# A change to a kernel

A Trainium2 kernel in raw Bass. Each change is traced through the code before it is run; then its result is given, and at the end why.

## The inputs

From the reference program:

~~~python
kernel_name = 'mk_flamingo_gated_d4_seqx_r8_6d53f1'
~~~

The reference program's inputs, by name, type and shape:

~~~text
x: float32 [16, 256, 128]
ctx_1024: float32 [16, 64, 128]
mask_Bx1xSxS2_ik1: int32 [16, 1, 256, 64]
g_xattn: float32 [4]
g_ffn: float32 [4]
L0_xattn_WQ: float32 [16, 128, 64]
L0_xattn_WK: float32 [16, 128, 64]
L0_xattn_WV: float32 [16, 128, 64]
L0_xattn_WO: float32 [1024, 128]
L0_ffn_weight: float32 [128, 128]
L0_ffn_bias: float32 [128]
L0_ffn_delta_w: float32 [128, 4]
L0_ffn_delta_act: float32 [1]
L1_xattn_Wv: float32 [8, 8]
L1_xattn_Wk: float32 [8, 8]
L1_xattn_Wq: float32 [8, 8]
L1_ffn_proj: float32 [128, 16]
L1_ffn_C1: float32 [16, 64]
L1_ffn_Win1: float32 [129, 64]
L1_ffn_Wout1: float32 [512, 64]
L1_ffn_C2: float32 [16, 64]
L1_ffn_Win2: float32 [513, 64]
L1_ffn_Wout2: float32 [128, 64]
L2_xattn_w_sim: float32 [384]
L2_xattn_b_sim: float32 [1]
L2_xattn_W_qv: float32 [512, 128]
L2_xattn_b_qv: float32 [128]
L2_ffn_input_ids: int32 [2, 64]
L2_ffn_gate_w: float32 [16, 128]
L2_ffn_gate_b: float32 [16]
L2_ffn_w13: float32 [16, 128, 128]
L2_ffn_w2: float32 [16, 128, 64]
L2_ffn_w13_s: float32 [128, 128]
L2_ffn_w2_s: float32 [128, 64]
L3_xattn_Wq: float32 [128, 128]
L3_xattn_bq: float32 [128]
L3_xattn_Wk: float32 [128, 128]
L3_xattn_bk: float32 [128]
L3_xattn_Wv: float32 [128, 128]
L3_xattn_bv: float32 [128]
L3_xattn_Wp: float32 [128, 128]
L3_xattn_bp: float32 [128]
L3_ffn_Wg: float32 [128, 8]
L3_ffn_W_in: float32 [8, 128, 512]
L3_ffn_W_out: float32 [8, 256, 128]
~~~

## The kernel

This version passes the check below. Parts that the changes do not touch are left out, as marked.

~~~python
import concourse.bass as bass
from concourse import mybir
from contextlib import ExitStack
class Steps:
    def __init__(self, eng, sem):
        self.eng, self.sem, self.n, self.base = eng, sem, 0, 0
    def __call__(self, ins):
        ins.then_inc(self.sem, 1)
        self.n += 1
        self.eng.wait_ge(self.sem, self.base + self.n)
    def loop(self, start, end, per, body):
        before = self.n
        with self.eng.Fori(start, end) as i:
# ... lines 14 to 17 left out
def flamingo_stack(nc, A, out):
    f32, bf16, i32, u32 = mybir.dt.float32, mybir.dt.bfloat16, mybir.dt.int32, mybir.dt.uint32
    ALU, ACT, AX = mybir.AluOpType, mybir.ActivationFunctionType, mybir.AxisListType
    MUL, ADD, SUB, MAX, MIN = ALU.mult, ALU.add, ALU.subtract, ALU.max, ALU.min
    ds = bass.ds
    B, S, D, T = 16, 256, 128, 64
    NT = B * S // 128
    H, HD = 16, D // 16
    TPG = 4
    NG = NT // TPG
    BPG = TPG * 128 // S
    GW = TPG * 128
    HT = H * T
# ... lines 31 to 34 left out
    NE3, F3, TOP3 = 8, 256, 2
    CAP3 = -(-TOP3 * B * S * 5 // (4 * NE3))
    ROUND = 1.5 * 2 ** 22
    ctx = ExitStack()
    with ctx:
# ... lines 40 to 48 left out
        big_a, big_b = sb("big_a", [128, B * HT]), sb("big_b", [128, B * HT])
# ... lines 50 to 54 left out
        xnT = sb("xnT", [128, 2, GW])
# ... lines 56 to 88 left out
        psum = ctx.enter_context(nc.psum_tensor("bank", [128, 8 * 512], f32))
        bank = [psum[:, 512 * i:512 * (i + 1)] for i in range(8)]
# ... lines 91 to 119 left out
        class Front:
            def __init__(self):
                self.xn, self.xT, self.xT_evac = sem("front_xn"), sem("front_xT"), sem("front_xT_evac")
                self.lg, self.lg_evac = sem("front_lg"), sem("front_lg_evac")
                self.lgT, self.lgT_evac = sem("front_lgT"), sem("front_lgT_evac")
        att_sems, narrow = Att(), Narrow()
        front_sems = Front()
# ... lines 127 to 132 left out
        ent_z, ent_root, ent_delta, ent_sqrt, routed = (sem("ent_z"), sem("ent_root"), sem("ent_delta"),
                                                       sem("ent_sqrt"), sem("routed"))
# ... lines 135 to 141 left out
        e = type("L2Experts", (), {name: sem(f"e_{name}") for name in (
            "c4", "cT", "cT_evac", "h", "silu", "act", "o", "o_read", "routed")})
        k3 = type("L3Experts", (), {name: sem(f"k_{name}") for name in (
            "h", "gelu", "act", "o", "acc", "p", "oh", "prefix", "max", "exp", "routed")})
        dma_w = [sem(f"dma_late{n}") for n in range(4)]
        COL_W1, COL_W3, COL_W2, COL_IN1, COL_IN2, COL_BQ, COL_BK, COL_BSIM = range(8)
        ROW_L0, ROW_QV, ROW_P = range(3)
        region = [NT * 128]
        def late(parts, *shape):
            n = 1
            for k in shape:
                n *= k
            start, region[0] = region[0], region[0] + n
            v = big_b[0:parts, start:start + n]
            names = " ".join("abc"[:len(shape)])
            return v.rearrange(f"p ({names}) -> p {names}", **dict(zip("abc", shape))) if len(shape) > 1 else v
        def scratch(store, at, parts, *shape):
            n = 1
            for k in shape:
                n *= k
            v = store[0:parts, at:at + n]
            names = " ".join("abc"[:len(shape)])
            return v.rearrange(f"p ({names}) -> p {names}", **dict(zip("abc", shape))) if len(shape) > 1 else v
        ctxN = scratch(big_a, 10240, T, B, D)
        xnT_all = big_b[:, 0:NT * 128]
        proj1, win1, wout1T = late(128, E1), late(128, 2, R1), late(128, 2, 128)
        win2, wout2T, cc = late(128, 4, R1), late(128, D), late(48, 2, R1)
        wqv = late(128, 4, D)
        gatewT, w13, w2T = late(128, NE2), late(128, 2, (NE2 + 2) * F2), late(128, NE2 // 2 + 1, D)
        wg3, w_in3, w_out3 = late(128, NE3), late(128, NE3, 2 * F3), late(128, 2 * NE3, D)
        late_loads = [[(proj1, A["proj1"]), (win2, A["win2"])],
                      [(wqv, A["wqv"]), (ctxN, A["ctxN"])],
                      [(gatewT, A["gatewT"]), (w13, A["w13"]), (w2T, A["w2T"])],
                      [(wg3, A["wg3"]), (w_in3, A["w_in3"]), (w_out3, A["w_out3"])]]
        for half in range(2):
            rows_h = slice(64 * half, 64 * half + 64)
            late_loads[0] += [(win1[:, half], A["win1"]), (wout2T[rows_h], A["wout2T"]),
                              (wout1T[rows_h], A["wout1T"].rearrange("r (u h d) -> r u h d", u=2, h=2)[:, :, half]),
                              (cc[0:E1, half], A["c1"]), (cc[32:32 + E1, half], A["c2"])]
        p4, p4T, prT = scratch(big_a, 0, 128, TPG, T), scratch(big_a, 512, T, GW), scratch(big_a, 1024, 128, GW)
        m1, rs4, wt, hc = (scratch(big_a, 1536, 128, NT), scratch(big_a, 1568, 128, 2, TPG), scratch(big_a, 1584, 128, 2, 2),
                           scratch(big_a, 1600, 128, 2))
        ew, mrow, wb = scratch(big_a, 1664, 2, S), scratch(big_a, 1920, 2, 4), scratch(big_a, 2048, 128, 2, D)
        u2, g2, rb = scratch(att, 0, T, B, D), scratch(att, 2048, 128, B * T), scratch(att, 3072, 1, B * T)
        mx8, ix8f = scratch(big_a, 4352, 128, NT, 8), scratch(big_a, 4864, 128, NT, 8)
        ix8 = big_a[:, 4608:4864].bitcast(u32).rearrange("p (t k) -> p t k", k=8)
        comb3 = att[:, 0:768].bitcast(bf16).rearrange("p (t k) -> p t k", t=NT)
        c4 = att[:, 768:1024].bitcast(bf16).rearrange("p (j k) -> p j k", j=TPG)
        cT = att[0:3 * NE2, 1024:1280].bitcast(bf16)
        sg, act2 = scratch(att, 1280, 128, 2, GW), scratch(att, 2304, 128, 2, GW)
        pr, idx2, val2 = scratch(big_a, 0, 128, NT, NE3), scratch(big_a, 768, 128, 2, NT), scratch(big_a, 832, 128, 2, NT)
        onehot_b = big_a[:, 896:1152].bitcast(bf16)
# ... lines 194 to 200 stand in the diff
        qT = att[:, 2 * HT + 512:2 * HT + 1024].rearrange("p (n s) -> p n s", n=2)
        oF = att[:, 2 * HT:2 * HT + 512].rearrange("p (c s) -> p c s", c=2)
        vz = vals[:, 0:4, :].rearrange("p a d -> p (a d)").rearrange("p (n k e) -> p n k e", n=2, k=8)
        keys_mid = att[:, 0:B * T]
        zs, z, ztmp, s1, s2, et1, et2, scan0 = (scratch(big_a, 512 * k, 128, NT, E1) for k in range(8))
        small = scratch(big_a, 4096, 128, 8, NT)
        a4, aT = scratch(big_a, 4352, 128, TPG, 128), scratch(big_a, 4864, 48, GW)
        g1s, g2s, z1s, z2s = (scratch(big_a, 5376 + 512 * k, 128, GW) for k in range(4))
        hT = scratch(big_a, 8192, 128, 4, GW)
        block = ctx.enter_context(nc.Block())
        w0 = big_b[:, 0:4 * 16 * 128].rearrange("p (w h d) -> p w h d", w=4, h=H)
        wqT, wkT, wvT, wo = (w0[0:64, k] for k in range(4))
        wqkT = big_b[:, 4 * 2048:5 * 2048].rearrange("p (h d) -> p h d", h=H)
        g0 = big_a[:, :].rearrange("p (b n) -> p b n", b=B)
        g1, g3 = (store[:, 0:B * HT // 2].rearrange("p (b n) -> p b n", b=B) for store in (big_b, big_a))
        @block.sync
        def _(sp):
            for dst, src in ((wkT, "wkT0"), (wqT, "wqT0")):
                sp.dma_start(dst, A[src]).then_inc(dma_wqk, 16)
            for dst, src in ((wvT, "wvT0"), (wo, "wo0")):
                sp.dma_start(dst, A[src]).then_inc(dma_wvo, 16)
            sp.dma_start(ctxT[:, :], A["ctxT"]).then_inc(dma_ctx, 16)
            for dst, src in ((head_of, "head_of"), (tg, "gates"), (ident, "ident"), (identb, "identb"), (spread3, "spread3"),
                             (tri, "tri"), (onesb, "onesb"), (causal, "causal")):
                sp.dma_start(dst[:, :], A[src]).then_inc(dma_const, 16)
            for half in range(2):
                sp.dma_start(negI[64 * half:64 * half + 64, :], A["negI"][:, 0:HT // 2]).then_inc(dma_const, 16)
            for r in range(4):
                for part in range(2):
                    at = 32 * r + 4 * part
                    sp.dma_start(sel[at:at + 4, :], A["spread3"][0:4, 0:4 * T]).then_inc(dma_const, 16)
            sp.dma_start(x[:, :, :], A["x"]).then_inc(dma_x, 16)
            sp.dma_start(wblk[:, :, :], A["blk1"]).then_inc(dma_blk, 16)
            for k, (dst, src) in enumerate(((deltas, "deltas"), (kconst, "kconst"), (rows, "rows"), (colb, "colb"),
                                            (gateb, "gateb"), (vbias3, "vbias3"), (wq0, "wq0"), (wp3, "wp3"))):
                sp.dma_start(dst[:], A[src]).then_inc(dma_late, 16)
            sp.dma_start(pbias3[:, :], A["rows"][:, ROW_P, :].broadcast_to([128, D])).then_inc(dma_bias, 16)
            sp.wait_ge(layer_done, 1)
            for half in range(2):
                sp.dma_start(mask_int[64 * half:64 * half + 64, :].rearrange("p (b s) -> p b s", b=B),
                             A["mask"]).then_inc(dma_mask, 16)
            sp.wait_ge(layer_done, 3)
            for n, loads in enumerate(late_loads):
                for dst, src in loads:
                    sp.dma_start(dst, src).then_inc(dma_w[n], 16)
            sp.dma_start(wblk[:, :, :], A["blk3"]).then_inc(dma_blk, 16)
            with sp.Fori(0, NG) as g:
                sp.wait_ge(k3.acc, NE3 * g + NE3)
                sp.dma_start(out[:, ds(TPG * g, TPG), :], x[:, ds(TPG * g, TPG), :]).then_inc(dma_out, 16)
            sp.wait_ge(dma_out, 16 * NG)
        @block.tensor
        def _(pe):
# ... lines 253 to 269 left out
            def attention0(s, G):
# ... lines 271 to 357 left out
                with pe.Fori(1, B - 2) as b:
# ... lines 359 to 505 left out
            def quantised_ffn():
# ... lines 507 to 527 left out
                with pe.Fori(1, NG - 1) as g:
                    turn(g)
                turn(NG - 1, last=True)
            def front(call, w, n_out):
                s = front_sems
# ... lines 533 to 538 left out
                def pair(u, first=False, last=False):
                    for q in range(2):
                        g = 2 * u + q
                        pe.wait_ge(s.xT_evac, NG * call + g + 1)
                        nc.tensor.matmul(bank[2 + q][0:n_out, :], w, xnT_all[:, ds(g * GW, GW)],
# ... lines 544 to 546 left out
                    for q in range(2):
                        ng = NG * call + 2 * u + q
                        pe.wait_ge(s.lgT_evac, ng + 1)
                        if not first:
                            pe.wait_ge(s.lg_evac, ng - 1)
# ... lines 552 to 558 left out
                with pe.Fori(1, NG // 2 - 1) as u:
                    pair(u)
                pair(NG // 2 - 1, last=True)
            def mumoe():
# ... lines 563 to 567 left out
                def rank1(g):
                    nc.tensor.matmul(bank[3][:, :], win1.rearrange("p k r -> p (k r)"), xnT_all[:, ds(g * GW, GW)],
# ... lines 570 to 618 left out
                with pe.Fori(2, NG - 1) as g:
# ... lines 620 to 718 left out
            def experts2():
# ... lines 720 to 726 left out
                def up(q, g, c, first=False):
                    r = (q * NC + c) % 2
                    if not (first and c < 2):
                        pe.wait_ge(e.act, NC * g + c - 1)
                    for k in range(2):
                        mm = nc.tensor.matmul(bank[3 * r + k][:, :], w13[:, k, c * 128:(c + 1) * 128],
                                              xnT_all[:, ds(g * GW, GW)], start=True, stop=True)
                    if c < NC - 1:
                        if c == 0:
                            pe.wait_ge(e.cT_evac, g + 1)
                        mm = nc.tensor.matmul(bank[3 * r + 2][:, :], spread3[:, c * 128:(c + 1) * 128], cT,
                                              start=True, stop=True)
                    mm.then_inc(e.h, 1)
                def down(q, g, c, first=False):
                    r, w = (q * NC + c) % 2, 128 if c < NC - 1 else F2
                    pe.wait_ge(e.act, NC * g + c + 1)
                    if c == 0 and not first:
                        pe.wait_ge(e.o_read, g)
                    for j in range(TPG):
                        mm = nc.tensor.matmul(bank[6][:, j * 128:(j + 1) * 128], act2[0:w, r, j * 128:(j + 1) * 128],
                                              w2T[0:w, c], start=(c == 0 and j == 0), stop=(c == NC - 1 and j == TPG - 1))
                    if c == NC - 1:
                        mm.then_inc(e.o, 1)
                def turn(q, g, first=False, last=False):
                    up(q, g, 0, first)
                    if not first:
                        down(1 - q, g - 1, NC - 1)
                    for c in range(1, NC):
                        up(q, g, c, first)
                        down(q, g, c - 1, first)
                        if c == NC - 2 and not last:
                            gate_transposes(g + 1)
                gate_transposes(0)
                turn(0, 0, first=True)
                turn(1, 1)
                with pe.Fori(1, NG // 2 - 1) as u:
                    turn(0, 2 * u)
                    turn(1, 2 * u + 1)
                turn(0, NG - 2)
                turn(1, NG - 1, last=True)
                down(1, NG - 1, NC - 1)
            def experts3():
                def prefix_sums():
                    pe.wait_ge(k3.oh, 1)
                    nc.tensor.matmul(bank[6][:, :], tri[:, :], onehot_b, start=True, stop=True)
                    nc.tensor.matmul(bank[7][:, :], onesb[:, :], onehot_b, start=True, stop=True).then_inc(k3.prefix, 1)
                def turn(g, first=False):
                    tokens = xnT_all[:, ds(g * GW, GW)]
                    def up(ex):
                        for f in range(2):
                            n = 2 * ex + f
                            r = n % 3
                            if n >= 3:
                                pe.wait_ge(k3.act, 2 * NE3 * g + n - 2)
                            elif not first:
                                pe.wait_ge(k3.act, 2 * NE3 * g - (0, 2, 1)[n])
                            for k in range(2):
                                c = k * F3 + f * 128
                                mm = nc.tensor.matmul(bank[2 * r + k][:, :], w_in3[:, ex, c:c + 128], tokens,
                                                      start=True, stop=True)
                            mm.then_inc(k3.h, 1)
                    def down(ex):
                        pe.wait_ge(k3.act, 2 * NE3 * g + 2 * ex + 2)
                        if not (first and ex < 2):
                            pe.wait_ge(k3.acc, NE3 * g + ex - 1)
# ... lines 792 to 807 stand in the diff
                with pe.Fori(1, NG) as g:
                    turn(g)
            fold_layer0()
            pe.wait_ge(dma_const, 18 * 16)
            pe.wait_ge(kernel0_evac, 8 + 2 * H)
            layer1_keys()
            pe.wait_ge(keys_evac, 4)
            attention0(att_sems, g0)
            pe.wait_ge(layer_done, 1)
            quantised_ffn()
            pe.wait_ge(layer_done, 2)
            pe.wait_ge(g_built, B)
            pe.wait_ge(mask_done, 1)
            narrow_attention(1, narrow, g1)
            pe.wait_ge(layer_done, 3)
            pe.wait_ge(dma_w[0], 12 * 16)
            front(0, proj1, E1)
            similarity_tables()
            mumoe()
            pe.wait_ge(layer_done, 4)
            similarity_attention()
            pe.wait_ge(layer_done, 5)
            pe.wait_ge(dma_blk, 32)
            layer3_keys()
            pe.wait_ge(dma_w[2], 3 * 16)
            pe.wait_ge(keys_evac, 6)
            front(1, gatewT, NE2)
            experts2()
            pe.wait_ge(layer_done, 6)
            pe.wait_ge(g_built, 2 * B)
            narrow_attention(3, narrow, g3)
            pe.wait_ge(layer_done, 7)
            pe.wait_ge(dma_w[3], 3 * 16)
            front(2, wg3, NE3)
            experts3()
        @block.scalar
        def _(act):
            step = Steps(act, act_step)
            def fold_weights():
                for n in range(0, 8, 2):
                    act.wait_ge(kernel0_mm, n + 1)
                    act.wait_ge(kernel0_evac, n)
                    src = bank[n][:, :]
                    if n < 4:
                        nc.scalar.copy(wqkT[:, 4 * n:4 * n + 4], src.rearrange("p (h d) -> p h d", h=4)).then_inc(kernel0_evac, 1)
                    else:
                        m = 2 * (n - 4)
                        for par in range(2):
                            cp = nc.scalar.copy(wvo[:, par, m:m + 2],
                                                src.rearrange("p (c q d) -> p c q d", c=2, q=2)[:, :, par])
                        cp.then_inc(kernel0_evac, 1)
            def layer0_keys():
                for n in range(0, 2 * H, 2):
                    act.wait_ge(kernel0_mm, 8 + n + 1)
                    act.wait_ge(kernel0_evac, 8 + n)
                    nc.scalar.copy(g0[:, 8 * (n % 2):8 * (n % 2) + 8, (n // 2) * T:(n // 2 + 1) * T],
                                   bank[n % 8][:, :].rearrange("p (b t) -> p b t", b=8)).then_inc(kernel0_evac, 1)
            def attention0(s):
                scale = 64 ** -0.5
                def feature_evac(b):
                    act.wait_ge(s.xT, b + 1)
                    nc.scalar.copy(xnT[:, 0, 0:S], bank[6][:, 0:S]).then_inc(s.xT_evac, 1)
                def maxima_evac(b):
                    act.wait_ge(s.nmT, b + 1)
                    nc.scalar.copy(nsplitT[:, :, :], bank[6][0:2 * H, 256:384].bitcast(bf16)
# ... lines 873 to 879 left out
                def evacuations(b, ahead=2):
                    nc.scalar.activation(warm[:, 0:1], tg[0:1, 0:1], ACT.Exp)
                    for r in range(2):
                        act.wait_ge(s.v, 2 * b + r + 1)
                        nc.scalar.copy(vals[:, 4 * r:4 * r + 4], bank[4 + r][:, :].rearrange("p (c d) -> p c d", c=4)) \
                            .then_inc(s.v_evac, 1)
                    for k in range(4):
# ... lines 887 to 889 left out
                        nc.scalar.copy(probsT[:, k // 2, (k % 2) * 512:(k % 2 + 1) * 512], bank[4 + k % 2][:, :]) \
# ... lines 891 to 900 left out
                with act.Fori(1, B - 2) as b:
# ... lines 902 to 906 left out
            def narrow_attention(L, s, scale):
                wide, t0 = L == 3, 0 if L == 1 else B
                def feature_evac(b):
                    act.wait_ge(s.xT, t0 + b + 1)
                    nc.scalar.copy(xnT[:, b % 2, 0:S], bank[6][:, 0:S]).then_inc(s.xT_evac, 1)
# ... lines 912 to 915 left out
                def maxima_evac(b):
                    act.wait_ge(s.nmT, t0 + b + 1)
                    nc.scalar.copy(msplitT[:, :], bank[4][:, 0:128].bitcast(bf16)).then_inc(s.nmT_evac, 1)
# ... lines 919 to 923 left out
                def output_evac(b):
                    act.wait_ge(s.o, t0 + b + 1)
                    nc.scalar.copy(oF.rearrange("p c s -> p (c s)"), bank[7]).then_inc(s.o_evac, 1)
                def turned_evac(b):
                    act.wait_ge(s.yT, b + 1)
                    nc.scalar.copy(xnT[:, 0, S:2 * S], bank[6][:, S:2 * S]).then_inc(s.yT_evac, 1)
# ... lines 930 to 947 left out
            def layer1_keys():
                for n in range(4):
                    act.wait_ge(keys_mm, n + 1)
                    nc.scalar.copy((keys_mid if n < 2 else khat)[:, (n % 2) * 512:(n % 2 + 1) * 512],
# ... lines 952 to 955 left out
            def quantised_ffn():
                act.wait_ge(wq_T, 1)
                nc.scalar.copy(wq0T[:, :], bank[2][:, 0:128]).then_inc(wq_evac, 1)
                with act.Fori(0, NG) as g:
                    act.wait_ge(q_xT, g + 1)
                    nc.scalar.copy(xnT[:, 0], bank[0][:, :]).then_inc(q_xT_evac, 1)
            def front(call, n_out):
                s = front_sems
                def features(u):
                    for q in range(2):
                        g = 2 * u + q
                        act.wait_ge(s.xT, NG * call + g + 1)
                        nc.scalar.copy(xnT_all[:, ds(g * GW, GW)], bank[q][:, :]).then_inc(s.xT_evac, 1)
                def pair(u, last=False):
                    for q in range(2):
                        act.wait_ge(s.lgT, NG * call + 2 * u + q + 1)
                        nc.scalar.copy(lgT[0:n_out, q], bank[2 + q][0:n_out, :]).then_inc(s.lgT_evac, 1)
                    if not last:
                        features(u + 1)
                    for q in range(2):
                        g = 2 * u + q
                        act.wait_ge(s.lg, NG * call + g + 1)
                        nc.scalar.copy(lg[:, ds(TPG * g, TPG), 0:n_out],
                                       bank[4 + q][:, 0:TPG * n_out].rearrange("p (j e) -> p j e", j=TPG)) \
                            .then_inc(s.lg_evac, 1)
                features(0)
                with act.Fori(0, NG // 2 - 1) as u:
                    pair(u)
                pair(NG // 2 - 1, last=True)
            def mumoe():
                def gate_evac(g):
                    act.wait_ge(r_aT, g + 1)
                    nc.scalar.copy(aT, bank[0][0:48, :]).then_inc(r_aT_evac, 1)
                def rank_gates(g, k):
                    act.wait_ge(r_g, g + 1)
                    nc.scalar.copy((g1s, g2s)[k], bank[1 + k][:, :]).then_inc(r_g_evac, 1)
# ... lines 992 to 999 left out
                def turn(g, first=False, last=False):
                    for c in range(4):
                        act.wait_ge(r_h, 2 * g + c // 2 + 1)
                        nc.scalar.activation(hT[:, c], bank[4 + c % 2][:, :], ACT.Gelu).then_inc(r_h_evac, 1)
# ... lines 1004 to 1013 left out
                gate_evac(0)
                rank_gates(0, 0)
                logit_roots(1)
                turn(0, first=True)
                turn(1)
                delta_roots(1)
                with act.Fori(2, NG - 1) as g:
                    turn(g)
                turn(NG - 1, last=True)
            def similarity_tables():
                for n in range(2):
                    act.wait_ge(m.rb, n + 1)
                    nc.scalar.activation(rb[:, n * 512:(n + 1) * 512], bank[6 + n][0:1, :], ACT.Identity,
                                         bias=colb[0:1, COL_BSIM:COL_BSIM + 1]).then_inc(m.rb_evac, 1)
                for n in range(4):
                    act.wait_ge(m.u, n + 1)
                    nc.scalar.copy(u2[:, 4 * n:4 * n + 4], bank[n][0:T, :].rearrange("p (b d) -> p b d", b=4)) \
                        .then_inc(m.u_evac, 1)
            def similarity_attention():
                def feature_evac(g):
                    act.wait_ge(m.xT, g + 1)
                    nc.scalar.copy(xnT[:, g % 2], bank[0][:, :]).then_inc(m.xT_evac, 1)
                feature_evac(0)
                for g in range(NG):
                    act.wait_ge(m.sub, g + 1)
                    nc.scalar.activation(p4, p4, ACT.Exp).then_inc(m.exp, 1)
                    act.wait_ge(m.peak, g + 1)
                    nc.scalar.activation(ew, bank[6][0:2, 0:S], ACT.Exp, bias=mrow[:, 0:1],
                                         accum_out=mrow[:, 1:2]).then_inc(m.ew, 1)
                    act.wait_ge(m.pT, g + 1)
                    nc.scalar.copy(p4T, bank[2][0:T, :]).then_inc(m.pT_evac, 1)
                    if g + 1 < NG:
                        feature_evac(g + 1)
            def experts2():
                NC = NE2 // 2 + 1
                def gate_evac(g):
                    act.wait_ge(e.cT, g + 1)
                    nc.scalar.copy(cT, bank[7][0:3 * NE2, 0:256].bitcast(bf16)).then_inc(e.cT_evac, 1)
                def turn(q, g, last=False):
                    for c in range(NC):
                        r, w = (q * NC + c) % 2, 128 if c < NC - 1 else F2
                        act.wait_ge(e.h, NC * g + c + 1)
                        nc.scalar.activation(sg[0:w, r], bank[3 * r][0:w, :], ACT.Silu).then_inc(e.silu, 1)
                        if c == NC - 2 and not last:
                            gate_evac(g + 1)
                gate_evac(0)
                with act.Fori(0, NG // 2 - 1) as u:
                    turn(0, 2 * u)
                    turn(1, 2 * u + 1)
# ... lines 1063 to 1069 stand in the diff
            def ln_roots(n):
                if n > 0:
                    nc.scalar.activation(warm[:, n:n + 1], ones[0:1, 0:1], ACT.Sqrt)
                act.wait_ge(ln_var, n + 1)
                nc.scalar.activation(rstd[:, :], lnt[:, 3], ACT.Sqrt).then_inc(ln_root, 1)
            fold_weights()
            act.wait_ge(dma_const, 18 * 16)
            nc.scalar.activation(tg[:, :], tg[:, :], ACT.Tanh).then_inc(gates_done, 1)
            act.wait_ge(dma_late, 8 * 16)
            exp2_deltas()
            layer0_keys()
            ln_roots(0)
            layer1_keys()
            attention0(att_sems)
            act.wait_ge(layer_done, 1)
            ln_roots(1)
            quantised_ffn()
            act.wait_ge(layer_done, 2)
            ln_roots(2)
            narrow_attention(1, narrow, D ** -0.5)
            act.wait_ge(layer_done, 3)
            ln_roots(3)
            front(0, E1)
            similarity_tables()
            mumoe()
            act.wait_ge(layer_done, 4)
            ln_roots(4)
            similarity_attention()
            act.wait_ge(layer_done, 5)
            ln_roots(5)
            for n in range(2):
                act.wait_ge(keys_mm, 4 + n + 1)
                nc.scalar.activation(khat[:, n * 512:(n + 1) * 512], bank[n][:, :], ACT.Identity,
                                     bias=colb[:, COL_BK:COL_BK + 1]).then_inc(keys_evac, 1)
            front(1, NE2)
            act.wait_ge(front_sems.lg_evac, 2 * NG)
            nc.scalar.activation(lg[:, :, :], lg[:, :, :], ACT.Sigmoid).then_inc(scores2_ready, 1)
            experts2()
            act.wait_ge(layer_done, 6)
            ln_roots(6)
            narrow_attention(3, narrow, HD ** -0.5)
            act.wait_ge(layer_done, 7)
            ln_roots(7)
            front(2, NE3)
            act.wait_ge(k3.max, 1)
            nc.scalar.activation(pr, pr, ACT.Exp).then_inc(k3.exp, 1)
            experts3()
        @block.gpsimd
        def _(pool):
            step = Steps(pool, pool_step)
            def spread_keys(G):
                with pool.Fori(0, B) as b:
# ... lines 1122 to 1138 left out
                                                ADD).then_inc(biased, 1)
            def quantised_ffn():
                with pool.Fori(0, NG) as g:
                    pool.wait_ge(q_rounded, g + 1)
                    blocks = [xn[:, k].rearrange("p j (n k) -> p (j n) k", k=32) for k in range(2)]
                    nc.gpsimd.tensor_tensor(blocks[1], blocks[0], qsc[:, 1, :].unsqueeze(2).broadcast_to([128, 16, 32]),
                                            MUL).then_inc(q_done, 1)
            def mumoe():
                def turn(g, first=False):
                    if not first:
                        pool.wait_ge(r_aT, g)
                    nc.gpsimd.tensor_copy(a4.rearrange("p j (k e) -> p j k e", k=4)[:, :, 0:2, 0:E1],
                                          zs[:, ds(TPG * g, TPG), :].unsqueeze(2).broadcast_to([128, TPG, 2, E1])) \
                        .then_inc(r_a4, 1)
                pool.wait_ge(routed, 1)
                step(nc.gpsimd.memset(a4, 0.0))
                turn(0, first=True)
                with pool.Fori(1, NG // 2) as g:
                    turn(g)
                pool.wait_ge(routed, 2)
                with pool.Fori(NG // 2, NG) as g:
                    turn(g)
            def similarity_keys():
                nc.gpsimd.tensor_scalar(g2, ctxT[:, :], colb[:, COL_W3:COL_W3 + 1], colb[:, COL_W1:COL_W1 + 1],
                                        MUL, ADD).then_inc(m.g2, 1)
            def similarity_norms():
                pool.wait_ge(stats_ready, 2)
                pool.wait_ge(m.xn, 1)
                for g in range(1, NG):
                    if g > 1:
                        pool.wait_ge(m.hc, g - 1)
                    for j in range(TPG):
                        t = TPG * g + j
                        ins = nc.gpsimd.tensor_scalar(xn[:, g % 2, j], x[:, t], mean[:, t:t + 1], rstd[:, t:t + 1], SUB, MUL)
                    ins.then_inc(m.xn, 1)
            def gate_copies():
                def turn(g, first=False):
                    if not first:
                        pool.wait_ge(e.cT, g)
                    nc.gpsimd.tensor_copy(c4[:, :, 0:3 * NE2], comb3[:, ds(TPG * g, TPG), :]).then_inc(e.c4, 1)
                    if first:
                        pool.wait_ge(keys_evac, 6)
                    for k in range(B // NG):
                        b = B // NG * g + k
                        nc.gpsimd.tensor_tensor(g3[:, b].rearrange("p (h t) -> p h t", h=H // 2) if first else
                                                g3[:, ds(b, 1), :].rearrange("p a (h t) -> p (a h) t", h=H // 2),
                                                khat[:, ds(b * T, T)].unsqueeze(1).broadcast_to([128, H // 2, T]),
                                                head8[:, :].unsqueeze(2).broadcast_to([128, H // 2, T]), MUL).then_inc(g_built, 1)
                step(nc.gpsimd.memset(c4, 0.0))
# ... lines 1188 to 1193 stand in the diff
            spread_keys(g1)
            quantised_ffn()
            pool.wait_ge(layer_done, 1)
            pool.wait_ge(dma_mask, 32)
            nc.gpsimd.tensor_scalar(notmask.rearrange("p b s -> p (b s)"), mask_int, 0, None, ALU.is_equal).then_inc(mask_done, 1)
            attention_norms(1, narrow)
            pool.wait_ge(layer_done, 3)
            similarity_keys()
            mumoe()
            similarity_norms()
            pool.wait_ge(e.routed, 1)
            gate_copies()
# ... lines 1206 to 1211 stand in the diff
            tensor_scalar, tensor_tensor, stt = (nc.vector.tensor_scalar, nc.vector.tensor_tensor,
                                                 nc.vector.scalar_tensor_tensor)
            step(nc.vector.memset(ones[:, :], 1.0))
            step(nc.vector.memset(msplit[:, :, :], 0.0))
            def fold_weights():
                for n in range(1, 8, 2):
                    dve.wait_ge(kernel0_mm, n + 1)
                    dve.wait_ge(kernel0_evac, n)
                    src = bank[n][:, :]
                    if n < 4:
                        nc.vector.tensor_copy(wqkT[:, 4 * n:4 * n + 4], src.rearrange("p (h d) -> p h d", h=4)).then_inc(kernel0_evac, 1)
                    else:
                        m = 2 * (n - 4)
                        for par in range(2):
                            cp = nc.vector.tensor_copy(wvo[:, par, m:m + 2],
                                                       src.rearrange("p (c q d) -> p c q d", c=2, q=2)[:, :, par])
                        cp.then_inc(kernel0_evac, 1)
            def layer0_keys():
                for n in range(1, 2 * H, 2):
                    dve.wait_ge(kernel0_mm, 8 + n + 1)
                    dve.wait_ge(kernel0_evac, 8 + n)
                    nc.vector.tensor_copy(g0[:, 8 * (n % 2):8 * (n % 2) + 8, (n // 2) * T:(n // 2 + 1) * T],
                                          bank[n % 8][:, :].rearrange("p (b t) -> p b t", b=8)).then_inc(kernel0_evac, 1)
                    if n == 1:
                        dve.wait_ge(dma_x, 16)
                    for t in (n - 1, n):
                        ins = nc.vector.bn_stats(stats[:, t], x[:, t])
                step(ins)
            def inverse_root(dst, v, root, r, t):
                step(nc.vector.reciprocal(r, root))
                step(tensor_tensor(t, r, r, MUL))
                step(stt(t, t, -0.5, v, MUL, MUL))
                step(stt(dst, t, 1.5, r, ADD, MUL))
            def ln_statistics(n):
                me, ve, mo, vo = (stats[:, :, k] for k in (1, 2, 4, 5))
                step(tensor_tensor(lnt[:, 0], me, mo, SUB))
                step(tensor_tensor(mean[:, :], me, mo, ADD))
                step(tensor_scalar(mean[:, :], mean[:, :], 0.5, None, MUL))
                step(tensor_tensor(lnt[:, 1], ve, vo, ADD))
                step(stt(lnt[:, 2], lnt[:, 0], 0.25, lnt[:, 0], MUL, MUL))
                step(stt(lnt[:, 3], lnt[:, 1], 1.0 / D, lnt[:, 2], MUL, ADD))
                tensor_scalar(lnt[:, 3], lnt[:, 3], LN_EPS, None, ADD).then_inc(ln_var, 1)
                dve.wait_ge(ln_root, n + 1)
                inverse_root(rstd[:, :], lnt[:, 3], rstd[:, :], lnt[:, 0], lnt[:, 1])
            def norm(dst, t):
                return tensor_scalar(dst, x[:, t], mean[:, ds(t, 1)], rstd[:, ds(t, 1)], SUB, MUL)
            def residual(n, t, o, out_read, count, tiles=1, statistics=True):
                view = x[:, ds(t, tiles), :].rearrange("p j d -> p (j d)")
                gate = tg[:, n // 2 + 4 * (n % 2):n // 2 + 4 * (n % 2) + 1]
# ... lines 1261 to 1430 left out
            def front(call):
                s = front_sems
# ... lines 1433 to 1442 left out
                with dve.Fori(1, NG // 2) as u:
                    pair(u)
                dve.wait_ge(s.lg_evac, NG * (call + 1))
            def wide(v, n=E1):
                return v.unsqueeze(2).broadcast_to([128, NT, n])
            class Entmax:
# ... lines 1449 to 1496 left out
                def gates(self):
# ... lines 1498 to 1507 left out
                    tt(o.zs, o.z, o.z, MUL).then_inc(routed, 1)
            def mumoe():
# ... lines 1510 to 1536 left out
                with dve.Fori(3, NG - 1) as g:
# ... lines 1538 to 1610 left out
            def route2():
# ... lines 1612 to 1628 left out
                ins.then_inc(e.routed, 1)
# ... lines 1630 to 1651 left out
                def pair(u, first=False):
                    turn(0, 2 * u, first)
                    turn(1, 2 * u + 1)
                pair(0, first=True)
                step.loop(1, NG // 2, 2 * (NC - 1), pair)
                output(NG - 1)
                token_statistics(TPG * (NG - 1), TPG)
            def route3():
                reduce = nc.vector.tensor_reduce
                wide8 = lambda v: v.unsqueeze(2).broadcast_to([128, NT, NE3])
                step(reduce(small3[:, 0], lg[:, :, 0:NE3], AX.X, MAX))
                tensor_tensor(pr, lg[:, :, 0:NE3], wide8(small3[:, 0]), SUB).then_inc(k3.max, 1)
                dve.wait_ge(k3.exp, 1)
                step(reduce(small3[:, 1], pr, AX.X, ADD))
                step(nc.vector.reciprocal(small3[:, 2], small3[:, 1]))
                step(tensor_tensor(pr, pr, wide8(small3[:, 2]), MUL))
                top8(pr)
                step(nc.vector.tensor_copy(idx2, ix8f.rearrange("p t k -> p k t")[:, 0:TOP3]))
                step(nc.vector.tensor_copy(val2, mx8.rearrange("p t k -> p k t")[:, 0:TOP3]))
                per_expert = [128, NE3, TOP3 * NT]
                flat = lambda v: v.rearrange("p k t -> p (k t)")
                step(tensor_tensor(onehot, flat(idx2).unsqueeze(1).broadcast_to(per_expert),
                                   kconst[:, 2, 0:NE3].unsqueeze(2).broadcast_to(per_expert), ALU.is_equal))
                nc.vector.tensor_copy(onehot_b, flat(onehot)).then_inc(k3.oh, 1)
                step(nc.vector.memset(restart, 1.0))
                step(nc.vector.memset(restart[:, :, 0:1], 0.0))
                dve.wait_ge(k3.prefix, 1)
                step(nc.vector.tensor_copy(flat(total), bank[7][:, :]))
                step(nc.vector.tensor_tensor_scan(flat(place), flat(restart), flat(total), 0.0, MUL, ADD))
                step(tensor_tensor(place, place, total, SUB))
                step(tensor_tensor(flat(place), flat(place), bank[6][:, :], ADD))
                step(stt(kept, place, float(CAP3), onehot, ALU.is_lt, MUL))
                step(tensor_tensor(gk, kept, flat(val2).unsqueeze(1).broadcast_to(per_expert), MUL))
                by_token = gk.rearrange("p e (k t) -> p e k t", k=TOP3)
                step(tensor_tensor(comb, by_token[:, :, 0], by_token[:, :, 1], ADD))
                step(reduce(small3[:, 3], comb.rearrange("p e t -> p t e"), AX.X, ADD))
                step(tensor_scalar(small3[:, 3], small3[:, 3], 1e-9, None, MAX))
                step(nc.vector.reciprocal(small3[:, 4], small3[:, 3]))
                step(stt(comb, comb, tg[:, 7:8], small3[:, 4].unsqueeze(1).broadcast_to([128, NE3, NT]), MUL, MUL))
                step.eng.drain().then_inc(k3.routed, 1)
            def experts3():
                def turn(g, first=False):
                    def add(ex):
                        dve.wait_ge(k3.o, NE3 * g + ex + 1)
                        if not (first and ex == 0):
                            dve.wait_ge(k3.acc, NE3 * g + ex)
                        for j in range(TPG):
                            t = x[:, ds(TPG * g + j, 1), :].rearrange("p a d -> p (a d)")
# ... lines 1700 to 1708 stand in the diff
                turn(0, first=True)
                with dve.Fori(1, NG) as g:
                    turn(g)
            fold_weights()
            dve.wait_ge(dma_const, 18 * 16)
            dve.wait_ge(dma_blk, 16)
            for k in range(3):
                w = wblk[:, k].rearrange("p (h d) -> p h d", h=H)
                ins = tensor_tensor(w, w, head_of[:, :].unsqueeze(2).broadcast_to([128, H, HD]), MUL)
            ins.then_inc(blk_ready, 1)
            step(tensor_tensor(head8[:, :], head_of[:, 0:H // 2], head_of[:, H // 2:H], ADD))
            quantised_weights()
            layer0_keys()
            dve.wait_ge(dma_late, 8 * 16)
            dve.wait_ge(gates_done, 1)
            ln_statistics(0)
            dve.wait_ge(kernel0_evac, 8 + 2 * H)
            dve.wait_ge(kernel0_mm, 8 + 2 * H)
            nc.vector.drain().then_inc(fold_used, 1)
            attention0(att_sems)
            nc.vector.drain().then_inc(layer_done, 1)
            dve.wait_ge(layer_done, 1)
            ln_statistics(1)
            quantised_ffn()
            nc.vector.drain().then_inc(layer_done, 1)
            dve.wait_ge(layer_done, 2)
            ln_statistics(2)
            nc.vector.drain().then_inc(stats_ready, 1)
            narrow_attention(1, narrow)
            nc.vector.drain().then_inc(layer_done, 1)
            dve.wait_ge(layer_done, 3)
            ln_statistics(3)
            front(0)
            mumoe()
            nc.vector.drain().then_inc(layer_done, 1)
            dve.wait_ge(layer_done, 4)
            ln_statistics(4)
            nc.vector.drain().then_inc(stats_ready, 1)
            similarity_attention()
            nc.vector.drain().then_inc(layer_done, 1)
            dve.wait_ge(layer_done, 5)
            ln_statistics(5)
            front(1)
            dve.wait_ge(scores2_ready, 1)
            route2()
            experts2()
            nc.vector.drain().then_inc(layer_done, 1)
            dve.wait_ge(layer_done, 6)
            ln_statistics(6)
# ... lines 1758 to 1823 left out
~~~

## The check

Each version is built for the chip and then run in the instruction-level simulator with its race detector on. The run must end, and the outputs must be finite and agree with the reference within bounds. A version can fail by a data race, a semaphore race, a deadlock, NaN or inf, wrong values, a read of memory that it has not written, or a refusal by the build. The simulator fills memory that was never written with NaN and refuses most reads of bytes that still belong to an earlier tile. The race detector takes semaphore waits and drains, with what follows from them, as order. Queue order serves between TensorE's matmuls and transposes, except in the row-tile case below; on another engine it does not order a compute instruction's write after an earlier compute instruction's read, whatever the distance. It also counts as data races, when nothing orders them, two engines on one PSUM bank and 32-partition quadrant, reads included; two matmuls from different row tiles of one tiling mode into one bank and quadrant; and two Pool instructions in which different Q7 cores both read or both write the same 16 partitions, the cores being counted from each operand's start partition. A wait on an engine's compute instruction covers its earlier compute instructions. Most reads of SBUF or PSUM bytes last written under another tensor's name are refused, padding included.

## Change 1, to the kernel above

~~~diff
--- before.py
+++ after.py
@@ -194,7 +194,7 @@
         onehot, restart, total, place, kept, gk = (scratch(big_a, 1152 + 512 * k, 128, NE3, 2 * NT) for k in range(6))
         comb = scratch(big_a, 5120, 128, NE3, NT)
         small3 = scratch(big_a, 5376, 128, 8, NT)
-        ga, hf = scratch(big_a, 6144, 128, 3, GW), scratch(big_a, 8192, 128, 4, GW)
+        ga, hf = scratch(big_a, 6144, 128, 3, GW), scratch(big_a, 8192, 128, 2 * NE3, GW)
         mask_int = big_a[:, 0:B * S].bitcast(i32)
         notmask = big_a[:, B * S:B * S * 3 // 2].bitcast(bf16).rearrange("p (b s) -> p b s", b=B)
         pT = att[:, 0:2 * HT].rearrange("p (i c s) -> p i c s", i=4, c=2)
@@ -792,16 +792,21 @@
                         for j in range(TPG):
                             for f in range(2):
                                 mm = nc.tensor.matmul(bank[6 + ex % 2][:, j * 128:(j + 1) * 128],
-                                                      hf[:, (2 * ex + f) % 4, j * 128:(j + 1) * 128],
+                                                      hf[:, 2 * ex + f, j * 128:(j + 1) * 128],
                                                       w_out3[:, 2 * ex + f], start=(f == 0), stop=(f == 1))
                         mm.then_inc(k3.o, 1)
+                    if first:
+                        for ex in range(NE3):
+                            up(ex)
+                            if ex == 3:
+                                prefix_sums()
+                        pe.wait_ge(k3.routed, 1)
+                        for ex in range(NE3):
+                            down(ex)
+                        return
                     up(0)
-                    if first:
-                        prefix_sums()
                     for ex in range(1, NE3):
                         up(ex)
-                        if first and ex == 1:
-                            pe.wait_ge(k3.routed, 1)
                         down(ex - 1)
                     down(NE3 - 1)
                 turn(0, first=True)
@@ -1063,7 +1068,11 @@
                 turn(0, NG - 2)
                 turn(1, NG - 1, last=True)
             def experts3():
-                with act.Fori(0, NG) as g:
+                for n in range(2 * NE3):
+                    act.wait_ge(k3.h, n + 1)
+                    nc.scalar.activation(ga[:, n % 3], bank[2 * (n % 3)][:, :], ACT.Gelu)
+                    nc.scalar.copy(hf[:, n], bank[2 * (n % 3) + 1][:, :]).then_inc(k3.gelu, 1)
+                with act.Fori(1, NG) as g:
                     for n in range(2 * NE3):
                         act.wait_ge(k3.h, 2 * NE3 * g + n + 1)
                         nc.scalar.activation(ga[:, n % 3], bank[2 * (n % 3)][:, :], ACT.Gelu).then_inc(k3.gelu, 1)
@@ -1188,6 +1197,10 @@
                 turn(0, first=True)
                 with pool.Fori(1, NG) as g:
                     turn(g)
+            def first_activations():
+                for n in range(2 * NE3):
+                    pool.wait_ge(k3.gelu, n + 1)
+                    nc.gpsimd.tensor_tensor(hf[:, n], hf[:, n], ga[:, n % 3], MUL).then_inc(k3.act, 1)
             pool.wait_ge(dma_const, 18 * 16)
             pool.wait_ge(fold_used, 1)
             pool.wait_ge(keys_evac, 4)
@@ -1206,6 +1219,7 @@
             pool.wait_ge(dma_bias, 16)
             step(nc.gpsimd.tensor_scalar(pbias3[:, :], pbias3[:, :], tg[:, 3:4], None, MUL))
             attention_norms(2, narrow)
+            first_activations()
         @block.vector
         def _(dve):
             step = Steps(dve, dve_step)
@@ -1700,9 +1714,13 @@
                             ins = stt(t, bank[6 + ex % 2][:, j * 128:(j + 1) * 128], comb[:, ex, ds(TPG * g + j, 1)], t,
                                       MUL, ADD)
                         ins.then_inc(k3.acc, 1)
+                    if first:
+                        for ex in range(NE3):
+                            add(ex)
+                        return
                     for n in range(2 * NE3):
                         dve.wait_ge(k3.gelu, 2 * NE3 * g + n + 1)
-                        tensor_tensor(hf[:, n % 4], ga[:, n % 3], bank[2 * (n % 3) + 1][:, :], MUL).then_inc(k3.act, 1)
+                        tensor_tensor(hf[:, n], ga[:, n % 3], bank[2 * (n % 3) + 1][:, :], MUL).then_inc(k3.act, 1)
                         if n % 2 and n > 1:
                             add(n // 2 - 1)
                     add(NE3 - 1)
~~~

### Trace

1. The diff, hunk by hunk.
 - SBUF views: `hf` grows from `4, GW` to `2 * NE3, GW` at offset 8192 of `big_a`; `ga` keeps 6144.
 - TensorE `down`: reads `hf[:, 2 * ex + f]` instead of index `% 4`.
 - TensorE `turn(first)`: all eight `up`, with `prefix_sums()` after ex 3, then `k3.routed`, then all eight `down`. `prefix_sums()` leaves its place after `up(0)`. Banks 0 to 7, semaphores `k3.h`, `k3.act`, `k3.oh`, `k3.prefix`, `k3.routed`, `k3.o`, `k3.acc`.
 - ScalarE: first trip writes `ga` by Gelu and copies the second bank into `hf[:, n]`, with `k3.gelu` on the copy; the loop starts at 1.
 - Pool: new `first_activations`, `hf[:, n] *= ga[:, n % 3]`, incrementing `k3.act`; called after `attention_norms(2, narrow)`.
 - VectorE: first trip only adds; later trips write `hf[:, n]`.

2. Does the larger `hf` fit? 2 * NE3 * GW = 16 * 512 = 8192, so it covers 8192 to 16384. `big_a` has B * HT = 16 * 1024 = 16384 columns. It ends exactly at the end. `g3` takes `store[:, 0:B * HT // 2]`, columns 0 to 8191. `ctxN` at 10240 and `hT` at 8192 belong to layers finished before `layer_done` 7. Route 3's scratch (`pr` at 0 through `small3` ending at 5632) and `ga` (6144 to 7680) lie below 8192. Closed.

3. Are counts of `k3.gelu` and `k3.act` still 16 per trip? Trip 0: 16 copies on ScalarE and 16 products on Pool. Trip 1: VectorE waits for `2 * NE3 * g + n + 1` = 17 at n = 0, met by ScalarE's loop at g = 1. For the last trip, g = 7 with NG = 8: waits 113 to 128, again met. Two engines increment `k3.act`; can they mix? VectorE's first increment follows `k3.gelu` 17, which follows `k3.h` 17, issued by TensorE after `down(7)`, which waited for `k3.act` 16. All Pool increments come before, so no semaphore race.

4. Operands of the Pool product: `hf[:, n]` and `ga[:, n % 3]` are both SBUF, so the ban on Pool touching PSUM is kept. Both are written by ScalarE before the copy's `k3.gelu`, and a wait on the copy covers the Gelu before it. ScalarE reading PSUM and writing SBUF is legal.

5. Reuse of `ga` in trip 0: ScalarE writes `ga[0]` again at n = 3 after `k3.h` 4. TensorE issued that after `pe.wait_ge(k3.act, 2 * NE3 * g + n - 2)` = 1, Pool's product 0. n = 15 waits for 13, product 12. At trip 1 the values `2 * NE3 * g - (0, 2, 1)[n]` are 16, 14, 15, the products 15, 13, 14, which are the last users of slots 0, 1, 2. Closed for `ga` and equally for the banks read by Gelu and copy.

6. Reuse of `hf` across trips: VectorE writes `hf[:, 0]` at g = 1 after `k3.gelu` 17, hence after `k3.h` 17, a TensorE instruction issued behind all downs of trip 0. Matmuls complete in program order, as the TensorE page of the Trainium skill has it. Closed.

7. Deadlock in the first trip? TensorE waits for `k3.oh` after n = 7; VectorE reaches that through `front`, `k3.max`, `k3.exp`. ScalarE gives `k3.exp` before `experts3()`, and needs nothing from the ups to do so. Pool's products need only ScalarE and the end of `attention_norms`. `up` n = 15 needs product 12 and no down. Downs need `k3.acc` ex - 1 from VectorE's add, which follows route 3. No cycle appears in the printed lines.

8. Banks 6 and 7: `prefix_sums` writes them, VectorE reads them in route 3, and `pe.wait_ge(k3.routed, 1)` follows the drain before any down. Closed.

9. The first ups write banks left by `front(2, wg3, NE3)`. Which waits cover each?
 - n = 0, r = 0: banks 0 and 1. ScalarE read them in `features`; TensorE waited for `s.xT_evac` NG * call + g + 1 on every g. Covered.
 - n = 1, r = 1: banks 2 and 3. ScalarE read them into `lgT`; TensorE waited for `s.lgT_evac` ng + 1. Covered.
 - n = 2, r = 2: banks 4 and 5. ScalarE reads them as `bank[4 + q][:, 0:TPG * n_out]` into `lg`, incrementing `lg_evac`.

10. The numbers for banks 4 and 5: in the last pair of call 2, ng = 22 and 23. TensorE waits for `pe.wait_ge(s.lg_evac, ng - 1)`, so 21 and 22. Counts 21 and 22 are the evacuations of ng = 20 and 21, the preceding pair. The evacuations of ng = 22 (bank 4) and 23 (bank 5) make the counts 23 and 24, and no printed TensorE wait asks for either. Lines 552 to 558 are left out; they hold the end of `pair` and the calls ahead of the loop, and the printed end of `front` is `pair(NG // 2 - 1, last=True)`.

11. What ordered them before the change? After `up(0)` the old code called `prefix_sums()`, whose `pe.wait_ge(k3.oh, 1)` follows VectorE's route 3, which follows `dve.wait_ge(s.lg_evac, NG * (call + 1))` = 24. So the old `up(1)`, with n = 2 on banks 4 and 5, came after both reads. That wait now stands after `up(3)`.

12. Does any new wait stand in? For `first`, n = 2 takes neither branch: `if n >= 3` is false and `elif not first` is false. n = 0 and n = 1 likewise wait for nothing. TensorE goes from the last transposes through four matmuls straight to `bank[2 * r + k]` = banks 4 and 5. ScalarE's last `lg` copies wait for `s.lg`, which says that the transposes are done, but nothing tells TensorE that the copies are done. The first wait linked to ScalarE is n = 3's `k3.act` 1, one step too late. Matmul n = 2 writes 128 partitions over 512 columns, so it shares every quadrant and the columns `0:TPG * n_out` with the copy.

13. Is this more than a theoretical overlap? The PSUM page of the Trainium skill states that a TensorE write and a ScalarE read on one bank and quadrant at once raise a collision and that hardware does not arbitrate. The check counts an unordered pair whatever the timing. The write after read is therefore a data race, on bank 4 and also on bank 5.

14. Remaining place: VectorE's first trip adds wait for `k3.o` ex + 1 and are ordered on `comb` by the route's own steps. No further fault there.

15. Weighing: space, counts, `ga`, `hf` and deadlock all close. The one fault is moving `prefix_sums()` behind `up(3)`, which takes away the only printed wait that covered the final `lg` evacuations before `up(1)` overwrites banks 4 and 5. It lies before every later new access and holds on every schedule by ordering. The remaining doubt is an unseen wait in lines 552 to 558. Forecast: a data race between TensorE's first write to bank 4 or 5 in `experts3` and ScalarE's last copies in `front`.

Verdict before the run: it fails with a data race (chance of passing: 8 in 100).

### Result

The version failed with a data race.

~~~text
PsumBankConflict: PSUM bank conflict (core 0): PE WRITE(bank) and the earlier Activation READ(bank) both use PSUM bank 4, partitions 0-31, and nothing orders them: the earlier instruction is Activation instruction #705 and engine PE is only synchronized with Activation instructions through #704.
Prior Instruction I-5681 : ACT TensorCopy wait:S[front_lg]>=23 out=[dt.float32@lg_set+384:[[512, 128], [16, 4], [1, 8]]] in=[dt.float32@bank_set+2048:[[4096, 128], [1, 32]]]  update:S[front_lg_evac]++1
Current Instruction I-4239 :  PE Matmult out=[dt.float32@bank_set+2048:[[4096, 128], [1, 512]]] in=[dt.float32@big_b_set:[[16384, 128], [1, 512]], dt.float32@big_b_set+9512:[[16384, 128], [1, 128]]] start_tensor_calc=True stop_tensor_calc=True tile_size=(128, 128) tile_position=(0, 0) 
~~~

## Trying a fix

Steps 9 to 12 hold: ACT's `front_lg` wait of 23 marks ng = 22, and PE's `Matmult` is n = 2 in bank 4. PE needs `front_sems.lg_evac` at 3 * NG = 24, which also covers bank 5, before `up(1)`; moving `prefix_sums()` back would delay the ups.

~~~diff
--- before.py
+++ after.py
@@ -797,4 +797,5 @@
                         mm.then_inc(k3.o, 1)
                     if first:
+                        pe.wait_ge(front_sems.lg_evac, 3 * NG)
                         for ex in range(NE3):
                             up(ex)
~~~

With NG = 8, three calls of `front` end `lg_evac` at 24, so the wait covers the last copies from banks 4 and 5. ScalarE makes them before it waits for `k3.max` and needs no up, so no cycle arises. No increment follows 24, hence no semaphore race. The `ga`, `hf` and bank 0 to 3 reuses already close by `k3.act` and the waits in `front`. A fault that the first one hid, perhaps through a left-out line, is the remaining risk. Chance of passing: 88 in 100.

The patched version passed the check.

The run confirms that `front_sems.lg_evac` at 24 orders the last copies before TensorE's writes, and shows no hidden fault; the patched version was not run on a chip. It cures, but with more order than needed: `up(0)` waits too, though it writes only banks 0 to 3 and needs no order after those copies. Between `up(0)` and `up(1)` would do. Across trips `hf` closes by `k3.gelu` 17, behind `k3.h` 17 and the downs, not by `k3.act` alone.

## Why change 1 failed

The deciding rule is the check's and the PSUM page's: two engines on one bank and quadrant need order. Before the change `k3.oh` gave it, through VectorE's `dve.wait_ge(s.lg_evac, NG * (call + 1))`. The page measures a collision error and wrong reads on trn2, so on a chip the result can be harmed when the two overlap; this version was not run on one.

The trace in hindsight. Steps 9 to 13 decided it, and they hold. The message settles the doubt on lines 552 to 558, which steps 10 and 15 left open: no order for that read came from there. Bank 5 is likely the same, though the message names only bank 4. The patched version's pass supports the trace's closing of space, counts, `ga`, `hf` and deadlock in the simulator. Step 7 rested partly on left-out lines of `attention_norms`.

To carry over. When a block holding a wait is moved later on a queue, list every PSUM bank and quadrant and every SBUF range that the queue touches between its old and new place, and find for each what orders it after the last conflicting access on another engine, by a DMA or, off TensorE or between its row tiles, on the same engine; in PSUM two reads by different engines conflict as well.
